# A change to a kernel

A Trainium2 kernel in raw Bass. Each change is traced through the code before it is run; then its result is given, and at the end why.

## The inputs

From the reference program:

~~~python
kernel_name = 'mk_hybrid_d1_jaxref_r8_8fa225'
~~~

The reference program's inputs, by name, type and shape:

~~~text
L0_attn_a_hidden_states: float32 [4, 512, 128]
L0_attn_a_ln1_g: float32 [128]
L0_attn_a_ln1_b: float32 [128]
L0_attn_a_wq: float32 [128, 128]
L0_attn_a_bq: float32 [128]
L0_attn_a_wk: float32 [128, 128]
L0_attn_a_bk: float32 [128]
L0_attn_a_wv: float32 [128, 128]
L0_attn_a_bv: float32 [128]
L0_attn_a_wproj: float32 [128, 128]
L0_attn_a_bproj: float32 [128]
L0_attn_a_ln2_g: float32 [128]
L0_attn_a_ln2_b: float32 [128]
L0_attn_a_w1: float32 [128, 512]
L0_attn_a_b1: float32 [512]
L0_attn_a_w2: float32 [512, 128]
L0_attn_a_b2: float32 [128]
L0_attn_b_Wq: float32 [128, 128]
L0_attn_b_bq: float32 [128]
L0_attn_b_Wk: float32 [128, 128]
L0_attn_b_bk: float32 [128]
L0_attn_b_Wv: float32 [128, 128]
L0_attn_b_bv: float32 [128]
L0_attn_b_Wo: float32 [128, 128]
L0_attn_b_bo: float32 [128]
L0_ffn_W1: float32 [8, 512, 128]
L0_ffn_W2: float32 [8, 128, 512]
L0_ffn_Wr: float32 [8, 128]
~~~

## The kernel

This version passes the check below. Parts that the changes do not touch are left out, as marked.

~~~python
from contextlib import ExitStack
import numpy as np
import concourse.bass as bass
from concourse import mybir
F32 = mybir.dt.float32
BF16 = mybir.dt.bfloat16
ALU = mybir.AluOpType
ACT = mybir.ActivationFunctionType
AXX = mybir.AxisListType.X
P = 128
B, S, D = 4, 512, 128
NT = B * S // P
TB = S // P
EPS = 1e-5
NH, HD, WIN = 16, 8, 64
STEP = WIN // 2
PAD = WIN // 4
SP_ = S + 2 * PAD
HALF = SP_ // 2
NG = 4
PIECES = 4
NPAIR = NH // 2
UNITS = [(k, odd) for k in range(TB) for odd in range(2)]
C0 = [P * k + STEP * odd for k, odd in UNITS]
NU = len(UNITS)
VW = HD + 1
SCALE_A = float(HD) ** -0.5
NW = (S - P) // (P // 2) + 1
SCALE_B = float(1.0 / np.sqrt(8))
NE, DFF = 8, 512
KF = DFF // P
DA = 4 * D
FA = DA // P
COLS = {}
# ... lines 35 to 37 left out
NC_ = sum(w for _, w in COLS.values())
PRIMED = {
# ... lines 40 to 72 left out
class Steps:
    def __init__(self, eng, sem, per, base=0):
        self.eng, self.sem, self.per, self.base, self.n = eng, sem, per, base, 0
    def begin(self, turn):
        self.turn, self.n = turn, 0
    def did(self, ins):
        ins.then_inc(self.sem, 1)
        self.n += 1
    def settle(self):
        self.eng.wait_ge(self.sem, self.turn * self.per + self.base + self.n)
    def end(self):
        assert self.n == self.per, (self.sem, self.n)
def program(nc, a, out):
    ctx = ExitStack()
    with ctx:
        def sb(name, shape, dt=F32):
            return ctx.enter_context(nc.sbuf_tensor(name, shape, dt))
        def sem(name):
            return ctx.enter_context(nc.semaphore(name))
        PS = ctx.enter_context(nc.psum_tensor("PS", [P, 8, 512], F32))
        X = sb("X", [P, NT, D])
        CST = sb("CST", [P, NC_])
        def cst(name):
            o, w = COLS[name]
            return CST[:, o:o + w]
        ident = cst("ident")
        WQ, WK, WV = sb("WQ", [P, D]), sb("WK", [P, D]), sb("WV", [P, D])
        WP, WVP = sb("WP", [64, 2, D]), sb("WVP", [P, D])
        W1A, W2A = sb("W1A", [P, DA]), sb("W2A", [P, FA, D])
        COLA = sb("COLA", [P, 4])
        B1A = sb("B1A", [P, FA])
        ROWS = sb("ROWS", [1, 5, D])
        BVA = sb("BVA", [64, 2])
        WQB, WKB, WVB, WOB = (sb(n, [P, D]) for n in ("WQB", "WKB", "WVB", "WOB"))
        COLB = sb("COLB", [P, 3])
        WRN, WRT = sb("WRN", [NE, D]), sb("WRT", [P, NE])
        W1R, W2R = sb("W1R", [P, NE * KF, D]), sb("W2R", [P, NE, DFF])
        WA = sb("WA", [P, 2, NE, DFF], BF16)
        WB = sb("WB", [P, 2, NE, KF, D], BF16)
        ONES = sb("ONES", [1, P])
# ... lines 113 to 116 left out
        BIASROW = sb("BIASROW", [1, 2, D])
        ST6, T3, MV = sb("ST6", [P, NT, 6]), sb("T3", [P, 4, NT]), sb("MV", [P, NT, 2])
        SM, VE, NHALF = sb("SM", [P, 4, NT]), sb("VE", [P, NT]), sb("NHALF", [P, NT])
        XN, XZ, HZ = (sb(n, [P, TB, D]) for n in ("XN", "XZ", "HZ"))
        XT = sb("XT", [P, SP_])
        QF = sb("QF", [P, 4, HALF])
        HI = sb("HI", [P, 2, HALF], BF16)
        QK = sb("QK", [P, 2, NG, SP_], BF16)
        QKM = sb("QKM", [P, 2, NG, 4, SP_], BF16)
        VB = sb("VB", [P, NU, 2, NPAIR, 2, 2, VW], BF16)
        NM = sb("NM", [P, 2, NH])
        R = sb("R", [P, 2, NH, WIN], BF16)
        PH, PL = sb("PH", [P, 2, NH * WIN], BF16), sb("PL", [P, 2, NH * WIN], BF16)
        PF = sb("PF", [P, 2, NH * WIN])
        DEN = sb("DEN", [P, 2, 2, NPAIR])
        C = sb("C", [P, 2, 2, NPAIR * HD])
        CTE, CTO = sb("CTE", [64, 2, SP_]), sb("CTO", [64, 2, SP_])
        RES2, HT = sb("RES2", [P, TB, D]), sb("HT", [P, S])
        H1 = sb("H1", [P, FA, S])
        FT = QK[:].rearrange("p m g c -> p (m g c)").bitcast(F32)[:, 0:B * S].rearrange("p (c s) -> p c s", s=S)
        FH, FL = (QKM[:, i].rearrange("p g h c -> p (g h c)")[:, 0:NT * P] for i in range(2))
        PR, PRE = sb("PR", [P, NT, NE]), sb("PRE", [P, NT, NE])
        CAND, TOP = (PF[:, i, 0:3 * NT * NE].rearrange("p (r j e) -> p r j e", j=NT, e=NE) for i in range(2))
        REST, SE = sb("REST", [P, NT, NE]), sb("SE", [P, NT, NE])
        GS = sb("GS", [P, 6, NT])
        GATE = sb("GATE", [P, NT, NE])
        XR = [W1R[:, NE * KF - NT + TB * c:NE * KF - NT + TB * c + TB, :] for c in range(B - 1)] + [XZ[:]]
        HF = W1R[:].rearrange("p (c k a) d -> p c k (a d)", c=2, k=KF)
        HH, HL = (W2R[:, 4 * i:4 * i + 4, :].bitcast(BF16).rearrange("p (c a) (g s) -> p c (a g) s", c=2, s=S)
                  for i in range(2))
        XBT, QB, KB, OT = (H1[:, i, :] for i in range(4))
        window = "p (w c) -> p w c"
        VN, PN, PT = (x.rearrange(window, c=P)[:, 0:NW, :] for x in
                      (PH[:].rearrange("p k c -> p (k c)").bitcast(F32), PF[:, 0, :], PF[:, 1, :]))
        BM, BS = sb("BM", [P, 2, NW]), sb("BS", [P, 2, NW])
        s = {n: sem(n) for n in (
            "ld_const", "ld_x", "ld_x_rest", "ld_qk", "ld_attn", "ld_router", "ld_w1", "ld_w2", "ld_rows",
            "pool_consts", "qk_weights", "qkm_zero", "ones_ready", "nhalf_ready", "bias_ps", "bias_ready",
            "bias_row_ps", "bias_row",
            "wt_ps", "wt_hi", "wt_lo", "wr_ps", "wr_ready",
            "a_steps", "p_steps", "h_steps", "h_var", "h_rstd", "a_xz", "a_xt_ps", "a_xt", "a_qk_ps", "a_qf", "a_qk", "a_mask",
            "a_v_ps", "a_vh", "a_vl", "a_s", "a_nm", "a_r", "a_st", "a_ph", "a_pf", "a_pl",
            "a_o", "a_c", "a_ct_ps", "a_ct", "a_proj_ps", "a_pl_pool", "a_res2", "a_hz", "a_ht_ps",
            "a_ht", "a_h_ps", "a_h1", "a_y_ps", "a_x",
            "f_steps", "f_xz", "f_xt_ps", "f_ft", "f_fl", "f_lg_ps", "f_lg", "f_gate", "f_exp", "a_var", "a_rstd", "f_var", "f_rstd", "b_var", "b_rstd",
            "f_z", "f_hf", "f_hh", "f_hl", "f_y", "f_x",
            "b_steps", "b_in_steps", "b_xz", "b_xt_ps", "b_xt", "b_qk_ps", "b_qk", "b_s", "b_m", "b_p", "b_pn",
            "b_pt_ps", "b_pt", "b_v_ps", "b_v", "b_o", "b_ot", "b_y_ps", "b_x",
            "out_done")}
        ctx.enter_context(nc.allow_non_contiguous_dma(reason="small columns of biases"))
        block = ctx.enter_context(nc.Block())
        @block.sync
        def _(sp):
            def load(dst, src, name):
                sp.dma_start(dst, src).then_inc(s[name], 16)
            xv = a["x"].rearrange("b (t p) d -> p (b t) d", p=P)
            col = "(p o) -> p o"
            row = "(o d) -> o d"
            load(X[:, 0:TB, :], xv[:, 0:TB, :], "ld_x")
# ... lines 176 to 200 left out
        LD_QK, LD_ROWS, LD_ATTN = 16 * 6, 16 * 10, 16 * 8
# ... lines 202 to 207 left out
            def rstd(k, name, n, c=TB, o=0):
                pool.wait_ge(s[name + "_var"], n)
                nc.gpsimd.tensor_tensor(SM[:, k, o:o + c], VE[:, o:o + c], NHALF[:, o:o + c], ALU.pow) \
                    .then_inc(s[name + "_rstd"], 1)
# ... lines 212 to 231 left out
            def unit_bias(turn, u):
                buf = u % 2
                pool.wait_ge(s["a_nm"], 1 + turn * 2 * NU + 2 * u + 2)
                if u >= 2:
                    pool.wait_ge(s["a_st"], 1 + turn * 2 * NU + 2 * (u - 1))
                else:
                    pool.wait_ge(s["a_st"], 1 + turn * 2 * NU)
                nc.gpsimd.tensor_tensor(
                    R[:, buf], NM[:, buf].unsqueeze(2).to_broadcast([P, NH, WIN]),
                    I64B[:].unsqueeze(1).to_broadcast([P, NH, WIN]), ALU.mult).then_inc(s["a_r"], 1)
            def probabilities_lo(b, u):
                pool.wait_ge(s["a_pf"], 1 + b * 2 * NU + 2 * u + 2)
                half = slice(512, 1024)
                nc.gpsimd.tensor_tensor(PL[:, u % 2, half], PF[:, u % 2, half], PH[:, u % 2, half], ALU.subtract) \
                    .then_inc(s["a_pl_pool"], 1)
            def units(b, last=False):
                for t in range(NU + 1):
                    if t < NU:
                        unit_bias(b, t)
                    if t:
                        probabilities_lo(b, t - 1)
                    if not last and t == 4:
                        rstd(0, "a", b * 2 + 3)
                    if not last and t == 5:
                        rstd(1, "a", b * 2 + 4)
# ... lines 257 to 269 left out
        FIRST_BANKS = (5, (4, 5) * 8)
        LATER_BANKS = (0, (1, 0) * 2 + (4, 5) * 6)
        EARLY = 4
        XT_BANK = ((4, 5, 4, 6), (6, 4, 5, 6))
        POOL_CONSTS, QK_WEIGHTS = 8, 8
        NWT = 2 * NE
        @block.tensor
        def _(pe):
# ... lines 278 to 280 left out
            def tr(dst, src, n=P):
                return nc.tensor.transpose(dst, src, ident[0:n, 0:n])
            def transpose_weights(i):
                e, second = i % NE, i // NE
                if e == 0:
                    pe.wait_ge(s["ld_w2" if second else "ld_w1"], 16)
                if i >= 4:
                    pe.wait_ge(s["wt_lo"], i - 3)
                for k in range(KF):
                    src = W2R[:, e, k * P:k * P + P] if second else W1R[:, e * KF + k, :]
                    last = tr(PS[:, i % 4, k * P:k * P + P], src)
                last.then_inc(s["wt_ps"], 1)
            def x_t(b, banks):
                pe.wait_ge(s["a_xz"], (b + 1) * TB)
                pe.wait_ge(s["a_nm"], 1 + b * 2 * NU)
                for j in range(TB):
                    last = tr(PS[:, banks[0], j * P:j * P + P], XZ[:, j, :])
                last.then_inc(s["a_xt_ps"], 1)
            def project_qk(b, blocks, banks):
                for n in blocks:
                    if n == 0:
                        pe.wait_ge(s["a_xt"], (b + 1) * 3)
                    if n == EARLY:
                        pe.wait_ge(s["a_c"], 1 + b * 2 * NU)
                    if n >= 2:
                        pe.wait_ge(s["a_qf"], b * 16 + n - 1)
                    m, g, h = n // 8, n // 2 % 4, n % 2
                    mm(PS[:, banks[1][n], 0:HALF], WQK3[:, m, g, :], XT[:, h * HALF:(h + 1) * HALF],
                       start=True, stop=True).then_inc(s["a_qk_ps"], 1)
            def units(b, steps, last=False):
                def scores(u):
                    for k in range(2):
                        pe.wait_ge(s["a_nm"], 1 + b * 2 * NU + max(0, 2 * u + k - 1) if u else b * 2 * NU)
                        for g in (2 * k, 2 * k + 1):
                            for w in range(2):
                                c = C0[u] + WIN * w
                                o = PS[64 * w:64 * w + 64, k, (g % 2) * 256:(g % 2) * 256 + 256]
                                last = mm(o, QK[:, 0, g, c:c + WIN], QKM[:, 1, g, :, c:c + WIN],
                                          start=g % 2 == 0, stop=g % 2 == 1, skip_group_check=True)
                        last.then_inc(s["a_s"], 1)
                def values(u):
                    if u:
                        pe.wait_ge(s["a_vl"], b * 2 * NU + 2 * u)
                    mm(PS[:, 6, 0:D], XT[:, C0[u]:C0[u] + P], WVP[:], start=True, stop=True) \
                        .then_inc(s["a_v_ps"], 1)
                def scores_t(u):
                    pe.wait_ge(s["a_r"], 1 + b * NU + u + 1)
                    for k in range(2):
                        pe.wait_ge(s["a_pf"], 1 + b * 2 * NU + (2 * (u - 1) + k + 1 if u else 0))
                        mm(PS[:, 2 + k, :], WONEB[:], R[:, u % 2, 8 * k:8 * k + 8, :], start=True, stop=False,
                           skip_group_check=True)
# ... lines 332 to 338 left out
                def weighted(u):
# ... lines 340 to 342 left out
                    pe.wait_ge(s["a_vl"], b * 2 * NU + 2 * u + 2)
                    pe.wait_ge(s["a_c"], 1 + b * 2 * NU + (2 * (u - 1) if u >= 2 else 0))
                    n = 4 * VW
                    for p in range(NPAIR):
# ... lines 347 to 353 left out
                def context_t(u):
                    pe.wait_ge(s["a_c"], 1 + b * 2 * NU + 2 * (u + 1))
                    pe.wait_ge(s["a_ct"], 1 + b * 2 * NU + 2 * u)
                    if u == 0:
                        pe.wait_ge(s["a_res2"], 1 + b)
                    tr(PS[:, 7, 0:P], C[:, u % 2].rearrange("q w c -> q (w c)")).then_inc(s["a_ct_ps"], 1)
# ... lines 360 to 376 left out
            def project(b):
                pe.wait_ge(s["a_ct"], 1 + (b + 1) * 2 * NU)
                for j in range(TB):
                    o = PS[:, 6, j * D:j * D + D]
                    mm(o, ONES[:], BIASROW[:, 0, :], start=True, stop=False)
                    for hh in range(2):
                        for ct in (CTE, CTO):
                            last = mm(o, ct[:, hh, PAD + j * P:PAD + j * P + P], WP[:, hh, :], start=False,
                                      stop=hh == 1 and ct is CTO)
                last.then_inc(s["a_proj_ps"], 1)
            def h_t(b):
                pe.wait_ge(s["a_hz"], (b + 1) * TB)
                for j in range(TB):
                    last = tr(PS[:, 7, j * P:j * P + P], HZ[:, j, :])
                last.then_inc(s["a_ht_ps"], 1)
            def hidden_a(b, f):
                if f == 0:
                    pe.wait_ge(s["a_ht"], b + 1)
                mm(PS[:, f, :], W1A[:, f * P:f * P + P], HT[:], start=True, stop=True).then_inc(s["a_h_ps"], 1)
            def output_a(b, tiles):
                pe.wait_ge(s["a_h1"], (b + 1) * FA)
                for j in tiles:
                    o = PS[:, 7, j * D:j * D + D]
                    mm(o, ONES[:], ROWS[:, 3, :], start=True, stop=False)
                    for k in range(FA):
                        last = mm(o, H1[:, k, j * P:j * P + P], W2A[:, k, :], start=False, stop=k == FA - 1)
                if j == TB - 1:
                    last.then_inc(s["a_y_ps"], 1)
            def route_x_t(f, c):
                pe.wait_ge(s["f_xz"], f * NT + (c + 1) * TB)
                if c >= 2:
                    pe.wait_ge(s["f_fl"], f * B + 1)
                for j in range(TB):
                    last = tr(PS[:, XT_BANK[f][c], j * P:j * P + P], XR[c][:, j, :])
                last.then_inc(s["f_xt_ps"], 1)
            def experts(f):
                def hidden(e, c, blocks=range(KF)):
                    i = f * NE * B + e * B + c
                    for k in blocks:
                        if isinstance(e, int) and e == 0 and c == 0:
                            pe.wait_ge(s["f_hh"], 1 + f * NE * B * KF)
                        else:
                            pe.wait_ge(s["f_hh"], 1 + i * KF - KF + k + 1)
                        o = PS[:, k, :]
                        wh, wl = WA[:, 0, e, k * P:k * P + P], WA[:, 1, e, k * P:k * P + P]
                        xh, xl = FH[:, c * S:c * S + S], FL[:, c * S:c * S + S]
                        mm(o, wh, xh, start=True, stop=False)
                        mm(o, wh, xl, start=False, stop=False)
                        mm(o, wl, xh, start=False, stop=True).then_inc(s["f_z"], 1)
                def outputs(e, c):
                    i = f * NE * B + e * B + c
                    pe.wait_ge(s["f_hl"], (i + 1) * KF)
                    pe.wait_ge(s["f_x"], i + 1)
                    for j in range(TB):
                        o = PS[:, 4 + c % 2, j * D:j * D + D]
                        for k in range(KF):
                            hh, hl = HH[:, c % 2, k, j * P:j * P + P], HL[:, c % 2, k, j * P:j * P + P]
                            mm(o, hh, WB[:, 0, e, k, :], start=k == 0, stop=False)
                            mm(o, hh, WB[:, 1, e, k, :], start=False, stop=False)
                            last = mm(o, hl, WB[:, 0, e, k, :], start=False, stop=k == KF - 1)
                    last.then_inc(s["f_y"], 1)
                def logits(c):
                    pe.wait_ge(s["f_ft"], f * B + c + 1)
                    for j in range(TB):
                        t = c * TB + j
                        last = mm(PS[:, 7, t * NE:t * NE + NE], FT[:, c, j * P:j * P + P], WRT[:], start=True,
                                  stop=True)
                    if c == B - 1:
                        last.then_inc(s["f_lg_ps"], 1)
                pe.wait_ge(s["f_fl"], f * B + 1)
                hidden(0, 0)
                if f:
                    route_x_t(f, 2)
                pe.wait_ge(s["f_fl"], f * B + 2)
                pe.wait_ge(s["b_x"], 1 + B) if f else pe.wait_ge(s["a_res2"], 1 + B)
                for k in range(KF):
                    hidden(0, 1, (k,))
                    if k < B - 1:
                        logits(k)
                route_x_t(f, B - 1)
                pe.wait_ge(s["f_fl"], f * B + 3)
                outputs(0, 0)
                logits(B - 1)
                hidden(0, 2)
                pe.wait_ge(s["f_fl"], (f + 1) * B)
                with pe.Fori(0, NE - 1) as e:
                    for c in range(B):
                        outputs(e if c < B - 1 else e + 1, (c + 1) % B)
                        hidden(e if c < B - 3 else e + 1, (c + 3) % B)
                outputs(NE - 1, 1)
                hidden(NE - 1, B - 1)
                for c in range(2, B):
                    outputs(NE - 1, c)
# ... lines 470 to 491 left out
            units(0, (0, 1))
            with pe.Fori(0, B - 1) as b:
                units(b, range(2, NU + 3))
                project_qk(b + 1, (4, 5), LATER_BANKS)
# ... lines 496 to 510 left out
            project(B - 1)
            route_x_t(0, 0)
            h_t(B - 1)
            for f in range(FA):
                hidden_a(B - 1, f)
            route_x_t(0, 1)
            route_x_t(0, 2)
            output_a(B - 1, range(TB))
            experts(0)
            def at(w):
                return w // 4, slice(w % 4 * P, w % 4 * P + P)
            def b_x_t(b):
                pe.wait_ge(s["b_xz"], (b + 1) * TB)
                for j in range(TB):
                    last = tr(PS[:, 6, j * P:j * P + P], XZ[:, j, :])
                last.then_inc(s["b_xt_ps"], 1)
            def b_qk(b):
                pe.wait_ge(s["b_xt"], b + 1)
                pe.wait_ge(s["b_x"], b + 1 if isinstance(b, int) else b)
                mm(PS[:, 7, :], WQB[:], XBT, start=True, stop=True).then_inc(s["b_qk_ps"], 1)
                mm(PS[:, 6, :], WKB[:], XBT, start=True, stop=True).then_inc(s["b_qk_ps"], 1)
            def b_scores(b):
                pe.wait_ge(s["b_qk"], (b + 1) * 2)
                for w in range(NW):
                    c = w * P // 2
                    i, cols = at(w)
                    ins = mm(PS[:, i, cols], QB[:, c:c + P], KB[:, c:c + P], start=True, stop=True)
                    if w in (3, NW - 1):
                        ins.then_inc(s["b_s"], 1)
                for w in range(NW):
                    c = w * P // 2
                    i, cols = at(w)
                    ins = mm(PS[:, 2 + i, cols], XBT[:, c:c + P], WVB[:], start=True, stop=True)
                    if w in (3, NW - 1):
                        ins.then_inc(s["b_v_ps"], 1)
            def b_p_t(b):
                for w in range(NW):
                    i, cols = at(w)
                    if w in (0, 4):
                        pe.wait_ge(s["b_pn"], b * 2 + i + 1)
                    ins = tr(PS[:, i, cols], PN[:, w, :])
                    if w in (3, NW - 1):
                        ins.then_inc(s["b_pt_ps"], 1)
            def b_weighted(b):
                pe.wait_ge(s["b_v"], (b + 1) * 2)
                for w in range(NW):
                    if w in (0, 4):
                        pe.wait_ge(s["b_pt"], b * 2 + w // 4 + 1)
                    c = w // 2 * P
                    last = mm(PS[:, 4 + w % 2, c:c + P], VN[:, w, :], PT[:, w, :], start=True, stop=True)
                last.then_inc(s["b_o"], 1)
            def b_output(b):
                pe.wait_ge(s["b_ot"], b + 1)
                for j in range(TB):
                    o = PS[:, 7, j * D:j * D + D]
                    mm(o, ONES[:], BIASROW[:, 1, :], start=True, stop=False)
                    last = mm(o, OT[:, j * P:j * P + P], WOB[:], start=False, stop=True)
                last.then_inc(s["b_y_ps"], 1)
            pe.wait_ge(s["f_x"], 2 + NE * B)
            b_x_t(0)
            b_qk(0)
            with pe.Fori(0, B - 1) as b:
                b_scores(b)
                b_p_t(b)
                b_x_t(b + 1)
                b_weighted(b)
                b_qk(b + 1)
                pe.wait_ge(s["b_qk"], (b + 1) * 2 + 1)
                b_output(b)
            b_scores(B - 1)
            b_p_t(B - 1)
            route_x_t(1, 0)
            b_weighted(B - 1)
            b_output(B - 1)
            route_x_t(1, 1)
            experts(1)
        @block.scalar
        def _(act):
            fn = nc.scalar.activation
            for name in PRIMED["scalar"]:
                act.sem_inc(s[name], 1)
            act.wait_ge(s["ld_qk"], LD_QK)
            for dst, src, name in ((W1R, a["W1"].rearrange("e (k p) d -> p (e k) d", p=P), "ld_w1"),
                                   (W2R, a["W2"].rearrange("e d f -> d e f"), "ld_w2"), (WRN, a["Wr"], "ld_router")):
                act.dma_start(dst[:], src).then_inc(s[name], 16)
            def weights_hi(i):
                e, second = i % NE, i // NE
                act.wait_ge(s["wt_ps"], i + 1)
                o = WB[:, 0, e].rearrange("p k d -> p (k d)") if second else WA[:, 0, e, :]
                fn(o, PS[:, i % 4, :], ACT.Copy).then_inc(s["wt_hi"], 1)
            def x_t(b, banks):
                act.wait_ge(s["a_xt_ps"], b + 1)
                for dst, src, w in ((PAD, 0, S), (0, 0, PAD), (PAD + S, S - PAD, PAD)):
                    fn(XT[:, dst:dst + w], PS[:, banks[0], src:src + w], ACT.Identity, scale=COLA[:, 0:1],
                       bias=COLA[:, 1:2]).then_inc(s["a_xt"], 1)
            def qk_out(b, blocks, banks):
                for n in blocks:
                    m, g = n // 8, n // 2 % 4
                    act.wait_ge(s["a_qk_ps"], b * 16 + n + 1)
                    act.wait_ge(s["a_qk"], 1 + b * 16 + (n - 3 if n >= 4 else 0))
                    fn(QF[:, n % 4, :], PS[:, banks[1][n], 0:HALF], ACT.Identity,
                       scale=SCALE_A if m == 0 else 1.0, bias=BQK3[:, m, g:g + 1]).then_inc(s["a_qf"], 1)
            def units(b, steps, last=False):
                def values_hi(u):
                    act.wait_ge(s["a_v_ps"], b * NU + u + 1)
                    for w in range(2):
                        rows = slice(64 * w, 64 * w + 64)
                        fn(VB[rows, u, 0, :, :, w, 0:HD].rearrange("q p h d -> q (p h) d"),
                           PS[rows, 6, 0:D].rearrange("q (c d) -> q c d", d=HD), ACT.Copy,
                           scale=cst("valid")[rows, u:u + 1]).then_inc(s["a_vh"], 1)
                def exponentials(u):
                    buf = u % 2
                    act.wait_ge(s["a_o"], 1 + b * NU + (u - 1 if u >= 2 else 0))
                    for k in range(2):
                        act.wait_ge(s["a_st"], 1 + b * 2 * NU + 2 * u + k + 1)
                        half = slice(512 * k, 512 * k + 512)
                        fn(PH[:, buf, half], PS[:, 2 + k, :], ACT.Exp).then_inc(s["a_ph"], 1)
                        fn(PF[:, buf, half], PS[:, 2 + k, :], ACT.Exp).then_inc(s["a_pf"], 1)
                def context_out(u):
                    k, odd = UNITS[u]
                    act.wait_ge(s["a_ct_ps"], 1 + b * NU + u + 1)
                    for w in range(2):
                        c = C0[u] + WIN * w
                        fn((CTO if odd else CTE)[:, :, c:c + WIN],
                           PS[64 * w:64 * w + 64, 7, 0:P].rearrange("c (h q) -> c h q", h=2), ACT.Copy) \
                            .then_inc(s["a_ct"], 1)
# ... lines 637 to 650 left out
            def h_t(b):
                act.wait_ge(s["a_ht_ps"], b + 1)
                fn(HT[:], PS[:, 7, :], ACT.Identity, scale=COLA[:, 2:3], bias=COLA[:, 3:4]).then_inc(s["a_ht"], 1)
            def gelu(b, k):
                act.wait_ge(s["a_h_ps"], b * FA + k + 1)
                fn(H1[:, k, :], PS[:, k, :], ACT.Gelu, bias=B1A[:, k:k + 1]).then_inc(s["a_h1"], 1)
            def route_x_t(f, c):
                act.wait_ge(s["f_xt_ps"], f * B + c + 1)
                fn(FH[:, c * S:c * S + S], PS[:, XT_BANK[f][c], :], ACT.Copy)
                fn(FT[:, c, :], PS[:, XT_BANK[f][c], :], ACT.Copy).then_inc(s["f_ft"], 1)
# ... lines 661 to 671 left out
            units(0, (0, 1))
            with act.Fori(0, B - 1) as b:
                units(b, range(2, NU + 3))
                qk_out(b + 1, range(4, 7), LATER_BANKS)
# ... lines 676 to 681 left out
            units(B - 1, range(2, NU + 3), last=True)
            route_x_t(0, 0)
            h_t(B - 1)
            for k in range(FA):
                gelu(B - 1, k)
            route_x_t(0, 1)
            route_x_t(0, 2)
            def experts(f):
                def silu(e, c, blocks=range(KF)):
                    i = f * NE * B + e * B + c
                    for k in blocks:
                        act.wait_ge(s["f_z"], i * KF + k + 1)
                        if isinstance(e, int) and e == 0 and c < 2:
                            act.wait_ge(s["f_y"], f * NE * B)
                        else:
                            act.wait_ge(s["f_y"], i - 1)
                        fn(HF[:, c % 2, k, :], PS[:, k, :], ACT.Silu).then_inc(s["f_hf"], 1)
                        fn(HH[:, c % 2, k, :], PS[:, k, :], ACT.Silu).then_inc(s["f_hh"], 1)
                silu(0, 0)
                if f:
                    route_x_t(f, 2)
                silu(0, 1, (0, 1))
                route_x_t(f, B - 1)
                silu(0, 1, (2, 3))
                act.wait_ge(s["f_lg"], f + 1)
                fn(PRE[:], PR[:], ACT.Exp).then_inc(s["f_exp"], 1)
                with act.Fori(0, NE - 1) as e:
                    for c in range(B):
                        silu(e if c < B - 2 else e + 1, (c + 2) % B)
                for c in range(2):
                    silu(NE - 1, c + 2)
            experts(0)
            def b_x_t(b):
                act.wait_ge(s["b_xt_ps"], b + 1)
                fn(XBT, PS[:, 6, :], ACT.Copy).then_inc(s["b_xt"], 1)
            def b_qk(b):
                for m, (dst, bank) in enumerate(((QB, 7), (KB, 6))):
                    act.wait_ge(s["b_qk_ps"], b * 2 + m + 1)
                    fn(dst, PS[:, bank, :], ACT.Identity, bias=COLB[:, m:m + 1]).then_inc(s["b_qk"], 1)
            halves = (slice(0, 4), slice(4, NW))
            def copy_windows(dst, bank, ws, name):
                n = P * (ws.stop - ws.start)
                fn(dst[:, ws, :], PS[:, bank, 0:n].rearrange("p (w c) -> p w c", c=P), ACT.Copy).then_inc(s[name], 1)
            def b_softmax(b):
                act.wait_ge(s["b_m"], b + 1)
                for w in range(NW):
                    cols = slice(w % 4 * P, w % 4 * P + P)
                    fn(PN[:, w, :], PS[:, w // 4, cols], ACT.Exp, scale=SCALE_B, bias=BM[:, 1, w:w + 1],
                       accum_out=BS[:, 0, w:w + 1]).then_inc(s["b_p"], 1)
                for i, ws in enumerate(halves):
                    act.wait_ge(s["b_v_ps"], b * 2 + i + 1)
                    copy_windows(VN, 2 + i, ws, "b_v")
            def b_p_t(b):
                for i, ws in enumerate(halves):
                    act.wait_ge(s["b_pt_ps"], b * 2 + i + 1)
                    copy_windows(PT, i, ws, "b_pt")
            b_x_t(0)
            b_qk(0)
            with act.Fori(0, B - 1) as b:
                b_softmax(b)
                b_p_t(b)
                b_x_t(b + 1)
                b_qk(b + 1)
            b_softmax(B - 1)
            b_p_t(B - 1)
            route_x_t(1, 0)
            route_x_t(1, 1)
            experts(1)
        @block.vector
        def _(dve):
            v = nc.vector
            for name in PRIMED["vector"]:
                dve.sem_inc(s[name], 1)
            dve.sem_inc(s["f_x"], 2)
            def weights_lo(i):
                e, second = i % NE, i // NE
                dve.wait_ge(s["wt_hi"], i + 1)
                hi, lo = (WB[:, c, e].rearrange("p k d -> p (k d)") if second else WA[:, c, e, :] for c in range(2))
                v.tensor_tensor(lo, PS[:, i % 4, :], hi, ALU.subtract).then_inc(s["wt_lo"], 1)
            def variance(st, tile, var, c=TB, o=0):
                at = slice(o, o + c)
                for j in range(c):
                    st.did(v.bn_stats(ST6[:, o + j, :], tile(j)))
                st.settle()
                st.did(v.tensor_tensor(T3[:, 0, at], ST6[:, at, 1], ST6[:, at, 4], ALU.add))
                st.did(v.tensor_tensor(T3[:, 1, at], ST6[:, at, 1], ST6[:, at, 4], ALU.subtract))
                st.did(v.tensor_tensor(T3[:, 2, at], ST6[:, at, 2], ST6[:, at, 5], ALU.add))
                st.settle()
                st.did(v.tensor_scalar(MV[:, at, 0], T3[:, 0, at], 0.5, None, ALU.mult))
                st.did(v.scalar_tensor_tensor(T3[:, 3, at], T3[:, 1, at], 0.25, T3[:, 1, at], ALU.mult, ALU.mult))
                st.settle()
                st.did(v.scalar_tensor_tensor(MV[:, at, 1], T3[:, 2, at], 1.0 / D, T3[:, 3, at], ALU.mult, ALU.add))
                st.settle()
                v.tensor_scalar(VE[:, at], MV[:, at, 1], EPS, None, ALU.add).then_inc(s[var], 1)
            def stats(st, tile, var, n, c=TB):
                variance(st, tile, var, c)
                dve.wait_ge(s[var.replace("var", "rstd")], n)
            def normalise(dst, tile, r, name, c=TB, o=0):
                for j in range(c):
                    v.tensor_scalar(dst[:, j, :], tile(j), MV[:, o + j, 0:1], SM[:, r, o + j:o + j + 1],
                                    ALU.subtract, ALU.mult).then_inc(s[name], 1)
            ps = Steps(dve, s["p_steps"], TB + 6 + 3 + TB + 16)
            st = Steps(dve, s["a_steps"], 3 * NU)
            hs = Steps(dve, s["h_steps"], 1 + TB + 6)
            def input_variance(b):
                ps.begin(b)
                variance(ps, lambda j: X[:, TB * b + j, :], "a_var")
            def input_second_variance(b):
                dve.wait_ge(s["a_rstd"], b * 2 + 1)
                ps.did(v.tensor_tensor(SM[:, 1, 0:TB], MV[:, 0:TB, 1], SM[:, 0, 0:TB], ALU.mult))
                ps.settle()
                ps.did(v.tensor_tensor(SM[:, 2, 0:TB], SM[:, 1, 0:TB], SM[:, 0, 0:TB], ALU.mult))
                ps.settle()
                v.tensor_scalar(VE[:, 0:TB], SM[:, 2, 0:TB], EPS, None, ALU.add).then_inc(s["a_var"], 1)
            def input_normalised(b):
                dve.wait_ge(s["a_rstd"], b * 2 + 2)
                ps.did(v.tensor_tensor(SM[:, 3, 0:TB], SM[:, 1, 0:TB], SM[:, 0, 0:TB], ALU.mult))
                ps.settle()
                normalise(XZ, lambda j: X[:, TB * b + j, :], 3, "a_xz")
            def input_once_normalised(b):
                for j in range(TB):
                    ps.did(v.tensor_scalar(XN[:, j, :], X[:, TB * b + j, :], MV[:, j, 0:1], SM[:, 0, j:j + 1],
                                           ALU.subtract, ALU.mult))
            def split_qk(b, n):
                m, g, h = n // 8, n // 2 % 4, n % 2
                cols = slice(h * HALF, (h + 1) * HALF)
                dve.wait_ge(s["a_qf"], b * 16 + n + 1)
                ps.did(v.tensor_copy(HI[:, n % 2, :], QF[:, n % 4, :]))
                ps.settle()
                v.scalar_tensor_tensor(QK[:, m, g, cols], HI[:, n % 2, :], cst("mk" if m else "mq"),
                                       QF[:, n % 4, :], ALU.mult, ALU.add).then_inc(s["a_qk"], 1)
            def one_head(b, m):
                dve.wait_ge(s["a_qk"], 1 + b * 16 + 8 * (m + 1))
                for i in range(4):
                    rows = slice(32 * i, 32 * i + 32)
                    v.tensor_copy(QKM[rows, m, :, i, :], QK[rows, m, :, :]).then_inc(s["a_mask"], 1)
            def units(b, steps, last=False):
                def maxima(u):
                    for k in range(2):
                        dve.wait_ge(s["a_s"], b * 2 * NU + 2 * u + k + 1)
                        dve.wait_ge(s["a_r"], 1 + b * NU + (u - 1 if u >= 2 else 0))
                        v.tensor_reduce(NM[:, u % 2, 8 * k:8 * k + 8],
                                        PS[:, k, :].rearrange("q (h c) -> q h c", c=WIN), op=ALU.max, axis=AXX,
                                        negate=True).then_inc(s["a_nm"], 1)
                def values_lo(u):
                    dve.wait_ge(s["a_vh"], b * 2 * NU + 2 * u + 2)
                    for w in range(2):
                        rows = slice(64 * w, 64 * w + 64)
                        hi, lo = (VB[rows, u, i, :, :, w, 0:HD].rearrange("q p h d -> q (p h) d") for i in range(2))
                        v.scalar_tensor_tensor(lo, PS[rows, 6, 0:D].rearrange("q (c d) -> q c d", d=HD),
                                               cst("valid")[rows, u:u + 1], hi, ALU.mult, ALU.subtract) \
                            .then_inc(s["a_vl"], 1)
                def probabilities_lo(u):
                    half = slice(0, 512)
                    dve.wait_ge(s["a_pf"], 1 + b * 2 * NU + 2 * u + 1)
                    v.tensor_tensor(PL[:, u % 2, half], PF[:, u % 2, half], PH[:, u % 2, half], ALU.subtract) \
                        .then_inc(s["a_pl"], 1)
                def normalised(u):
                    buf = u % 2
                    dve.wait_ge(s["a_o"], 1 + b * NU + u + 1)
                    dve.wait_ge(s["a_ct_ps"], 1 + b * NU + (u - 1 if u >= 2 else 0))
                    def o(hh):
                        return PS[64 * hh:64 * hh + 64, 4 + buf, 0:4 * VW * NPAIR].rearrange(
                            "q (p h w v) -> q h w p v", p=NPAIR, h=2, w=2)[:, hh]
# ... lines 846 to 876 left out
            def residual(b):
                dve.wait_ge(s["a_proj_ps"], 1 + b + 1)
                hs.begin(b)
                hs.did(v.tensor_tensor(RES2[:], PS[:, 6, :].rearrange("p (j d) -> p j d", d=D), XN[:], ALU.add))
                hs.settle()
                variance(hs, res, "h_var", o=TB)
                hs.end()
            def residual_normalised(b):
                dve.wait_ge(s["h_rstd"], b + 1)
                normalise(HZ, res, 0, "a_hz", o=TB)
            def output_a(b):
                dve.wait_ge(s["a_y_ps"], b + 1)
                xs = X[:, bass.ds(TB * b, TB), :]
                v.tensor_tensor(RES2[:], PS[:, 7, :].rearrange("p (j d) -> p j d", d=D), RES2[:], ALU.add) \
                    .then_inc(s["a_res2"], 1)
                dve.wait_ge(s["a_res2"], 1 + b + 1)
                v.tensor_tensor(xs, xs, RES2[:], ALU.add).then_inc(s["a_x"], 1)
            fs = Steps(dve, s["f_steps"], B * (TB + 6) + 14)
            def route_variance(f, c):
                if c == 0:
                    fs.begin(f)
                variance(fs, lambda j: X[:, TB * c + j, :], "f_var", o=TB * c)
            def route_normalised(f, c):
                dve.wait_ge(s["f_rstd"], f * B + c + 1)
                normalise(XR[c], lambda j: X[:, TB * c + j, :], 0, "f_xz", o=TB * c)
            def route_x_lo(f, c):
                dve.wait_ge(s["f_ft"], f * B + c + 1)
                cols = slice(S * c, S * c + S)
                v.tensor_tensor(FL[:, cols], PS[:, XT_BANK[f][c], :], FH[:, cols], ALU.subtract) \
                    .then_inc(s["f_fl"], 1)
# ... lines 907 to 964 left out
            def experts(f):
                def gates():
# ... lines 967 to 975 left out
                    def lowest(r, ks):
                        fs.settle()
                        fs.did(v.tensor_reduce(GS[:, ks, :], CAND[:, r], op=ALU.max, axis=AXX))
                        fs.settle()
                        fs.did(v.tensor_tensor(TOP[:, r], CAND[:, r], over(ks), ALU.is_equal))
                        fs.settle()
                    fs.did(v.scalar_tensor_tensor(CAND[:, 0], PR[:], 0.0, order, ALU.is_equal, ALU.mult))
                    lowest(0, 1)
                    fs.did(v.scalar_tensor_tensor(REST[:], TOP[:, 0], -3.0e38, PR[:], ALU.mult, ALU.add))
                    fs.settle()
                    fs.did(v.tensor_reduce(GS[:, 2, :], REST[:], op=ALU.max, axis=AXX))
                    fs.settle()
                    fs.did(v.tensor_tensor(SE[:], REST[:], over(2), ALU.is_equal))
                    fs.settle()
                    fs.did(v.tensor_tensor(CAND[:, 1], SE[:], order, ALU.mult))
                    lowest(1, 3)
                    fs.did(v.tensor_tensor(TOP[:, 2], TOP[:, 0], TOP[:, 1], ALU.add))
                    fs.settle()
                    dve.wait_ge(s["f_exp"], f + 1)
                    fs.did(v.tensor_tensor(SE[:], TOP[:, 2], PRE[:], ALU.mult))
                    fs.settle()
                    fs.did(v.tensor_reduce(GS[:, 4, :], SE[:], op=ALU.add, axis=AXX))
                    fs.settle()
                    fs.did(v.reciprocal(GS[:, 5, :], GS[:, 4, :]))
                    fs.settle()
                    v.tensor_tensor(GATE[:], SE[:], over(5), ALU.mult) \
                        .then_inc(s["f_gate"], 1)
                    fs.end()
                def hidden_lo(e, c, blocks=range(KF)):
                    i = f * NE * B + e * B + c
                    for k in blocks:
                        dve.wait_ge(s["f_hh"], 1 + i * KF + k + 1)
                        v.tensor_tensor(HL[:, c % 2, k, :], HF[:, c % 2, k, :], HH[:, c % 2, k, :], ALU.subtract) \
                            .then_inc(s["f_hl"], 1)
                def combine(e, c):
                    i = f * NE * B + e * B + c
                    dve.wait_ge(s["f_y"], i + 1)
                    for j in range(TB):
                        t = c * TB + j
                        last = v.scalar_tensor_tensor(X[:, t, :], PS[:, 4 + c % 2, j * D:j * D + D], GATE[:, t, gate_col(e)],
                                                      X[:, t, :], ALU.mult, ALU.add)
                    last.then_inc(s["f_x"], 1)
                def gate_col(e):
                    return bass.ds(e, 1)
                route_variance(f, B - 1)
                if f:
                    route_x_lo(f, 1)
                else:
                    hidden_lo(0, 0, (0, 1))
                route_normalised(f, B - 1)
                hidden_lo(0, 0, range(KF) if f else (2, 3))
                if f:
                    route_x_lo(f, 2)
# ... lines 1029 to 1032 left out
                dve.wait_ge(s["f_gate"], f + 1)
                with dve.Fori(0, NE - 1) as e:
                    for c in range(B):
                        combine(e, c)
                        hidden_lo(e if c < B - 2 else e + 1, (c + 2) % B)
                for c in range(B):
                    combine(NE - 1, c)
                    if c < B - 2:
                        hidden_lo(NE - 1, c + 2)
                dve.wait_ge(s["f_x"], 2 + NE * B * (f + 1))
            experts(0)
            bi = Steps(dve, s["b_in_steps"], TB + 6)
            bs = Steps(dve, s["b_steps"], 2 + 2 + 1)
            def b_variance(b):
                bi.begin(b)
                variance(bi, lambda j: X[:, TB * b + j, :], "b_var")
                bi.end()
            def b_normalised(b):
                dve.wait_ge(s["b_rstd"], b + 1)
                normalise(XZ, lambda j: X[:, TB * b + j, :], 0, "b_xz")
            halves = (slice(0, 4), slice(4, NW))
            def b_max(b):
                bs.begin(b)
                for i, ws in enumerate(halves):
                    dve.wait_ge(s["b_s"], b * 2 + i + 1)
                    n = P * (ws.stop - ws.start)
                    bs.did(v.tensor_reduce(BM[:, 0, ws], PS[:, i, 0:n].rearrange("p (w c) -> p w c", c=P), op=ALU.max,
                                           axis=AXX, negate=True))
                bs.settle()
                v.tensor_scalar(BM[:, 1, :], BM[:, 0, :], SCALE_B, None, ALU.mult).then_inc(s["b_m"], 1)
            def b_divide(b):
                dve.wait_ge(s["b_p"], (b + 1) * NW)
                bs.did(v.reciprocal(BS[:, 1, :], BS[:, 0, :]))
                bs.settle()
                bs.did(v.tensor_tensor(BS[:, 1, :], BS[:, 1, :], cst("cnt"), ALU.mult))
                bs.settle()
                for ws in halves:
                    n = ws.stop - ws.start
                    v.tensor_tensor(PN[:, ws, :], PN[:, ws, :], BS[:, 1, ws].unsqueeze(2).to_broadcast([P, n, P]),
                                    ALU.mult).then_inc(s["b_pn"], 1)
            def b_context(b):
                dve.wait_ge(s["b_o"], b + 1)
                bs.did(v.tensor_copy(OT, PS[:, 4, :]))
                bs.settle()
                mid = slice(P // 2, S - P // 2)
                v.tensor_tensor(OT[:, mid], OT[:, mid], PS[:, 5, 0:S - P], ALU.add).then_inc(s["b_ot"], 1)
                bs.end()
            def b_output(b):
                dve.wait_ge(s["b_y_ps"], b + 1)
                xs = X[:, bass.ds(TB * b, TB), :]
                v.tensor_tensor(xs, PS[:, 7, :].rearrange("p (j d) -> p j d", d=D), xs, ALU.add).then_inc(s["b_x"], 1)
            b_variance(0)
            b_normalised(0)
            with dve.Fori(0, B - 1) as b:
                b_max(b)
                b_variance(b + 1)
                b_divide(b)
                b_normalised(b + 1)
                b_context(b)
                b_output(b)
            dve.wait_ge(s["b_x"], B)
            route_variance(1, 0)
            b_max(B - 1)
            route_normalised(1, 0)
            route_variance(1, 1)
            b_divide(B - 1)
            route_normalised(1, 1)
            route_variance(1, 2)
            b_context(B - 1)
            route_normalised(1, 2)
            route_x_lo(1, 0)
            b_output(B - 1)
            dve.wait_ge(s["b_x"], 1 + B)
            experts(1)
PREFIX = {"a": "L0_attn_a_", "b": "L0_attn_b_", "f": "L0_ffn_"}
INPUTS = [("x", "L0_attn_a_hidden_states")] \
# ... lines 1109 to 1112 left out
def kernel(**inputs):
    import concourse.bacc as bacc
    from concourse.bass_utils import run_bass_kernel_spmd
    nc = bacc.Bacc("TRN2", target_bir_lowering=False, num_devices=1)
    arrays, args = {}, {}
    for name, given in INPUTS:
        arr = np.ascontiguousarray(inputs[given])
        arrays["in_" + name] = arr
        args[name] = nc.dram_tensor("in_" + name, arr.shape, F32, kind="ExternalInput").ap()
    arrays["in_cst"] = constants()
    args["cst"] = nc.dram_tensor("in_cst", (P, NC_), F32, kind="ExternalInput").ap()
    out = nc.dram_tensor("out", (B, S, D), F32, kind="ExternalOutput").ap()
# ... lines 1125 to 1128 left out
~~~

## The check

Each version is built for the chip and then run in the instruction-level simulator with its race detector on. The run must end, and the outputs must be finite and agree with the reference within bounds. A version can fail by a data race, a semaphore race, a deadlock, NaN or inf, wrong values, a read of memory that it has not written, or a refusal by the build. The simulator fills memory that was never written with NaN and refuses most reads of bytes that still belong to an earlier tile.

## Change 1, to the kernel above

~~~diff
--- before.py
+++ after.py
@@ -160,7 +160,7 @@
             "a_ht", "a_h_ps", "a_h1", "a_y_ps", "a_x",
             "f_steps", "f_xz", "f_xt_ps", "f_ft", "f_fl", "f_lg_ps", "f_lg", "f_gate", "f_exp", "a_var", "a_rstd", "f_var", "f_rstd", "b_var", "b_rstd",
             "f_z", "f_hf", "f_hh", "f_hl", "f_y", "f_x",
-            "b_steps", "b_in_steps", "b_xz", "b_xt_ps", "b_xt", "b_qk_ps", "b_qk", "b_s", "b_m", "b_p", "b_pn",
+            "b_max_steps", "b_steps", "b_in_steps", "b_xz", "b_xt_ps", "b_xt", "b_qk_ps", "b_qk", "b_s", "b_m", "b_p", "b_pn",
             "b_pt_ps", "b_pt", "b_v_ps", "b_v", "b_o", "b_ot", "b_y_ps", "b_x",
             "out_done")}
         ctx.enter_context(nc.allow_non_contiguous_dma(reason="small columns of biases"))
@@ -526,7 +526,6 @@
                 last.then_inc(s["b_xt_ps"], 1)
             def b_qk(b):
                 pe.wait_ge(s["b_xt"], b + 1)
-                pe.wait_ge(s["b_x"], b + 1 if isinstance(b, int) else b)
                 mm(PS[:, 7, :], WQB[:], XBT, start=True, stop=True).then_inc(s["b_qk_ps"], 1)
                 mm(PS[:, 6, :], WKB[:], XBT, start=True, stop=True).then_inc(s["b_qk_ps"], 1)
             def b_scores(b):
@@ -537,6 +536,7 @@
                     ins = mm(PS[:, i, cols], QB[:, c:c + P], KB[:, c:c + P], start=True, stop=True)
                     if w in (3, NW - 1):
                         ins.then_inc(s["b_s"], 1)
+            def b_values(b):
                 for w in range(NW):
                     c = w * P // 2
                     i, cols = at(w)
@@ -569,17 +569,19 @@
             pe.wait_ge(s["f_x"], 2 + NE * B)
             b_x_t(0)
             b_qk(0)
+            b_scores(0)
+            b_values(0)
             with pe.Fori(0, B - 1) as b:
-                b_scores(b)
+                b_x_t(b + 1)
+                pe.wait_ge(s["b_x"], 1 + b)
+                b_qk(b + 1)
                 b_p_t(b)
-                b_x_t(b + 1)
                 b_weighted(b)
-                b_qk(b + 1)
-                pe.wait_ge(s["b_qk"], (b + 1) * 2 + 1)
+                b_scores(b + 1)
                 b_output(b)
-            b_scores(B - 1)
+                b_values(b + 1)
+            route_x_t(1, 0)
             b_p_t(B - 1)
-            route_x_t(1, 0)
             b_weighted(B - 1)
             b_output(B - 1)
             route_x_t(1, 1)
@@ -728,6 +730,7 @@
                     cols = slice(w % 4 * P, w % 4 * P + P)
                     fn(PN[:, w, :], PS[:, w // 4, cols], ACT.Exp, scale=SCALE_B, bias=BM[:, 1, w:w + 1],
                        accum_out=BS[:, 0, w:w + 1]).then_inc(s["b_p"], 1)
+            def b_values(b):
                 for i, ws in enumerate(halves):
                     act.wait_ge(s["b_v_ps"], b * 2 + i + 1)
                     copy_windows(VN, 2 + i, ws, "b_v")
@@ -739,10 +742,12 @@
             b_qk(0)
             with act.Fori(0, B - 1) as b:
                 b_softmax(b)
+                b_x_t(b + 1)
+                b_values(b)
+                b_qk(b + 1)
                 b_p_t(b)
-                b_x_t(b + 1)
-                b_qk(b + 1)
             b_softmax(B - 1)
+            b_values(B - 1)
             b_p_t(B - 1)
             route_x_t(1, 0)
             route_x_t(1, 1)
@@ -1042,7 +1047,8 @@
                 dve.wait_ge(s["f_x"], 2 + NE * B * (f + 1))
             experts(0)
             bi = Steps(dve, s["b_in_steps"], TB + 6)
-            bs = Steps(dve, s["b_steps"], 2 + 2 + 1)
+            bm = Steps(dve, s["b_max_steps"], 2)
+            bs = Steps(dve, s["b_steps"], 2 + 1)
             def b_variance(b):
                 bi.begin(b)
                 variance(bi, lambda j: X[:, TB * b + j, :], "b_var")
@@ -1052,15 +1058,17 @@
                 normalise(XZ, lambda j: X[:, TB * b + j, :], 0, "b_xz")
             halves = (slice(0, 4), slice(4, NW))
             def b_max(b):
-                bs.begin(b)
+                bm.begin(b)
                 for i, ws in enumerate(halves):
                     dve.wait_ge(s["b_s"], b * 2 + i + 1)
                     n = P * (ws.stop - ws.start)
-                    bs.did(v.tensor_reduce(BM[:, 0, ws], PS[:, i, 0:n].rearrange("p (w c) -> p w c", c=P), op=ALU.max,
+                    bm.did(v.tensor_reduce(BM[:, 0, ws], PS[:, i, 0:n].rearrange("p (w c) -> p w c", c=P), op=ALU.max,
                                            axis=AXX, negate=True))
-                bs.settle()
+                bm.settle()
                 v.tensor_scalar(BM[:, 1, :], BM[:, 0, :], SCALE_B, None, ALU.mult).then_inc(s["b_m"], 1)
+                bm.end()
             def b_divide(b):
+                bs.begin(b)
                 dve.wait_ge(s["b_p"], (b + 1) * NW)
                 bs.did(v.reciprocal(BS[:, 1, :], BS[:, 0, :]))
                 bs.settle()
@@ -1083,16 +1091,20 @@
                 v.tensor_tensor(xs, PS[:, 7, :].rearrange("p (j d) -> p j d", d=D), xs, ALU.add).then_inc(s["b_x"], 1)
             b_variance(0)
             b_normalised(0)
-            with dve.Fori(0, B - 1) as b:
-                b_max(b)
-                b_variance(b + 1)
+            b_variance(1)
+            b_max(0)
+            def b_turn(b, ahead):
+                b_normalised(b + 1)
                 b_divide(b)
-                b_normalised(b + 1)
+                ahead()
                 b_context(b)
+                b_max(b + 1)
                 b_output(b)
+            with dve.Fori(0, B - 2) as b:
+                b_turn(b, lambda: b_variance(b + 2))
+            dve.wait_ge(s["b_x"], 1 + B - 2)
+            b_turn(B - 2, lambda: route_variance(1, 0))
             dve.wait_ge(s["b_x"], B)
-            route_variance(1, 0)
-            b_max(B - 1)
             route_normalised(1, 0)
             route_variance(1, 1)
             b_divide(B - 1)
~~~

### Trace

1. The diff in order.
 - Semaphore list: one new name, `b_max_steps`.
 - PE `b_qk`: loses its `b_x` wait (banks 7, 6).
 - PE `b_scores`: split, with the WVB matmuls (banks 2, 3) becoming `b_values`.
 - PE loop: scores(0) and values(0) are hoisted. A turn is now x_t(b+1), wait `b_x` >= 1+b, qk(b+1), p_t(b), weighted(b), scores(b+1), output(b), values(b+1). The wait on `b_qk` >= (b+1)*2+1 is removed, and `route_x_t(1, 0)` precedes `b_p_t(B - 1)`.
 - ACT: `b_values` is split from `b_softmax`, and a turn is softmax(b), x_t(b+1), values(b), qk(b+1), p_t(b).
 - DVE: `bm` (per 2) and `bs` (per 3) replace the old `bs` (per 5).
 - DVE loop: variance(1) and max(0) are hoisted. `b_turn` is normalised(b+1), divide(b), ahead, context(b), max(b+1), output(b). Turns 0 and 1 run in the Fori. Turn 2 is peeled with `route_variance(1, 0)` ahead, behind a wait `b_x` >= 3.

2. Semaphore budget. The printed list holds about 100 names and becomes about 101. The Trainium skill's overview gives 256 per NeuronCore, so there is room.

3. Step counters. `b_max` does two `bm.did`, settles at turn*2+2, and `bm.end()` sees n=2. Turns 0, 1, 2, 3 each run once. `bs` gets reciprocal and multiply in divide, then the copy in context, so n=3 at `bs.end()`. For turn 1 the settles wait for 4, 5, 6, with 3 left by turn 0. b_max(b+1) no longer adds to `b_steps`, and it runs after `b_context(b)` has closed the turn. `bi` runs turns 0, 1, then 2, 3 from b+2, ten steps each. `fs.begin(1)` is still called once, before route_variance(1, 1). The asserts hold.

4. Is `b_x` still counted properly? Old code waited `b_x` >= B after three outputs and >= 1+B after four, so one increment is primed. At b=0 the PE waits for 1, which is met; at b=1 for 2, so output(0) is done; at b=2 for 3. The old expression `b_qk(b + 1)` with a loop value waited for b+1, the same number. The integer call `b_qk(0)` waited for 1, the primed value only, so removing it loses no order.

5. Bank 7. qk(b+1) writes Q there after DVE output(b-1) has read it (step 4). output(b) writes it next. The removed wait guarded ACT's read of Q, but `b_scores(b + 1)` sits before output(b) and waits `b_qk` >= (b+2)*2, which is stronger. After the loop, output(3) follows `b_ot` >= 4, and DVE increments that after its output(2) in its FIFO queue.

6. Bank 6. x_t(1) writes it after scores(0) waited `b_qk` >= 2, so ACT had read K(0). qk(b+1) overwrites the transpose after `b_xt` >= b+2. x_t(b+2) follows scores(b+1), which waited for both copies. The moved `route_x_t(1, 0)` uses XT_BANK[1][0]=6: scores(3) waited `b_qk` >= 8, so the bank is free. Its next writer, route chunk 3, waits `f_fl` >= 5, after the DVE read.

7. Banks 0 and 1. Does scores(b+1) overwrite the transposed probabilities too early? weighted(b) waits `b_pt` for both halves just before, and those are ACT's copies. p_t(b) waits `b_pn`, which follows `b_p` >= (b+1)*NW, so softmax has read the scores. DVE max(b+1) reads under `b_s`; while it reads bank 0 the PE may write bank 1, a different bank.

8. Banks 2 and 3. values(b+1) is behind weighted(b), which waited `b_v` >= 2(b+1). Banks 4 and 5: weighted(b+1) is behind output(b), which waited `b_ot` >= b+1, so context has read both. `route_x_t(1, 1)` on bank 4 is behind output(3).

9. SBUF buffers on ACT.
 - XBT: ACT x_t(b+1) overwrites it while PE values(b) reads it? ACT waits `b_xt_ps` >= b+2, from transposes issued after values(b). The skill's TensorE page says matmuls complete in program order, so the reads are over.
 - QB and KB: rewritten under `b_qk_ps` of b+1, issued after scores(b).
 - VN: rewritten under `b_v_ps` of values(b+1), after weighted(b).
 - PT: rewritten under `b_pt_ps` of p_t(b+1), after weighted(b).
 - PN: softmax(b+1) follows ACT's own p_t(b), which waited `b_pt_ps`.
 - BS[:, 0]: softmax(b+1) waits `b_m` >= b+2, incremented after divide(b).
 - BM: max(b+1) writes after divide(b) saw all of `b_p`.

10. OT. context(b+1) writes under `b_o` >= b+2, and PE output(b) precedes that matmul. XZ: normalised(b+1) follows max(b), whose `b_s` implies x_t(b) was read and copied.

11. Early variance. normalised(0) is now directly followed by variance(1), which rewrites MV, and whose `b_var` lets Pool rewrite SM. Do the normalise reads come first? DVE is strict FIFO, and variance settles on its bn_stats, issued after the normalises, before touching MV. `b_var` is incremented later still. Passing code already lets one later increment stand for earlier instructions of a queue: `combine` attaches `f_x` only to the fourth. VE is rewritten only after `b_rstd` >= 1 showed Pool's read was over. The same holds for variance(b+2), after normalised(b+1) waited `b_rstd` >= b+2. This closes.

12. route_variance(1, 0) in turn 2 reads X tiles 0..3, written by output(0). The wait `b_x` >= 3 covers outputs 0 and 1. It rewrites MV, T3 and VE columns 0:4, last used by variance(3) and normalised(3), both earlier in the queue, with Pool's VE read covered by `b_rstd` >= 4. route_variance(1, 1) reads tiles 4..7 after `b_x` >= 4.

13. Deadlock, turn 0. Max(0) needs scores(0). PE x_t(1) needs normalised(1), at the start of turn 0. ACT softmax(0) needs max(0), then x_t(1), values(0), qk(1) all have PE producers already issued. PE p_t(0) needs divide(0); ACT p_t(0) follows, then weighted(0), context(0), scores(1), max(1). PE output(0) needs `b_ot`, and DVE output(0) gives `b_x`=2. Turn 1 asks for exactly 2 on the PE.
 Last turn: PE output(2) and values(3) are issued before route_x_t(1, 0), which waits on route_normalised(1, 0). That needs only `b_x` >= 4 and `f_rstd`, so no cycle. ACT reaches route_x_t(1, 0) after p_t(3), while the PE continues without it. Pool's rstd calls for b and f are left out; the DVE still emits four `b_var`, then `f_var`, in the same order.

14. Operands. No instruction gains a new operand kind; `b + 2` as an index has the form of the old `b + 1`. No SBUF growth.

15. Weighing. No fault is found. The riskiest new access is the MV and SM rewrite straight after normalised, closed by the bn_stats settle `st.settle()` and the FIFO queue. Next is bank 7 in output(b), closed by `pe.wait_ge(s["b_qk"], (b + 1) * 2)` inside scores(b+1). The unseen Pool lines leave a small doubt. The forecast is a pass.

Verdict before the run: it passes the check (chance of passing: 91 in 100).

### Result

The version passed the check.

## Why change 1 passed

A near version failed with a data race:

~~~text
RaceCondition: Single-core race (core 0)
READ(BS) without proper synchronization with prior op WRITE(BS) which is DVE instruction #1065, but this READ is only synchronized with DVE instructions through #1059.
Prior Instruction I-5569 : DVE Reciprocal wait:S[b_p]>=R[DVE_tmp_5566] out=[dt.float32@BS_set+7:[[14, 128], [1, 7]]] in=[dt.float32@BS_set:[[14, 128], [1, 7]]]  update:S[b_steps]++1
Current Instruction I-5571 : DVE TensorTensor wait:S[b_steps]>=3 out=[dt.float32@BS_set+7:[[14, 128], [1, 7]]] in=[dt.float32@BS_set+7:[[14, 128], [1, 7]], dt.float32@CST_set+362:[[377, 128], [1, 7]]] op=AluOpType.mult  update:S[b_steps]++1
~~~

From that version to this one:

~~~diff
--- before.py
+++ after.py
@@ -161,5 +161,5 @@
             "f_steps", "f_xz", "f_xt_ps", "f_ft", "f_fl", "f_lg_ps", "f_lg", "f_gate", "f_exp", "a_var", "a_rstd", "f_var", "f_rstd", "b_var", "b_rstd",
             "f_z", "f_hf", "f_hh", "f_hl", "f_y", "f_x",
-            "b_steps", "b_in_steps", "b_xz", "b_xt_ps", "b_xt", "b_qk_ps", "b_qk", "b_s", "b_m", "b_p", "b_pn",
+            "b_max_steps", "b_steps", "b_in_steps", "b_xz", "b_xt_ps", "b_xt", "b_qk_ps", "b_qk", "b_s", "b_m", "b_p", "b_pn",
             "b_pt_ps", "b_pt", "b_v_ps", "b_v", "b_o", "b_ot", "b_y_ps", "b_x",
             "out_done")}
@@ -1048,5 +1048,6 @@
             experts(0)
             bi = Steps(dve, s["b_in_steps"], TB + 6)
-            bs = Steps(dve, s["b_steps"], 2 + 2 + 1)
+            bm = Steps(dve, s["b_max_steps"], 2)
+            bs = Steps(dve, s["b_steps"], 2 + 1)
             def b_variance(b):
                 bi.begin(b)
@@ -1058,13 +1059,15 @@
             halves = (slice(0, 4), slice(4, NW))
             def b_max(b):
-                bs.begin(b)
+                bm.begin(b)
                 for i, ws in enumerate(halves):
                     dve.wait_ge(s["b_s"], b * 2 + i + 1)
                     n = P * (ws.stop - ws.start)
-                    bs.did(v.tensor_reduce(BM[:, 0, ws], PS[:, i, 0:n].rearrange("p (w c) -> p w c", c=P), op=ALU.max,
+                    bm.did(v.tensor_reduce(BM[:, 0, ws], PS[:, i, 0:n].rearrange("p (w c) -> p w c", c=P), op=ALU.max,
                                            axis=AXX, negate=True))
-                bs.settle()
+                bm.settle()
                 v.tensor_scalar(BM[:, 1, :], BM[:, 0, :], SCALE_B, None, ALU.mult).then_inc(s["b_m"], 1)
+                bm.end()
             def b_divide(b):
+                bs.begin(b)
                 dve.wait_ge(s["b_p"], (b + 1) * NW)
                 bs.did(v.reciprocal(BS[:, 1, :], BS[:, 0, :]))
~~~

The easiest place to break was the step target once `b_max(b + 1)` moved between `b_context(b)` and the next `b_divide`. `Steps.begin` stores a turn when the code is built, and the Fori body is built once. In this version `b_divide` calls `bs.begin(b)` itself, so its settles wait for b*3+1 and b*3+2, and context's for b*3+3. `b_max` keeps its own turn in `bm` on `b_max_steps`.

The near version has only `bs`, with five steps a turn, begun in `b_max`. When `b_turn` is built for the loop, the stored turn is the literal 0 from `b_max(0)`, so the settle after the reciprocal is fixed at 0*5+3. The message prints it: `wait:S[b_steps]>=3`. On trip 0 that is right, because the two maxima give 2 and the reciprocal 3. Before the reciprocal of trip 1 the counter already stands at 5+2=7, and 8 is needed, so the multiply may read `BS` before I-5569 has written it. The trip is likely 1, since the message does not name it.

The deciding rule is the message's demand for a synchronised read. The Trainium skill's VectorE page agrees: the DRAIN does not make a same-engine read-after-write safe.

The trace in hindsight. Step 3 decided the real risk. It recounts three `bs` steps a turn and waits 4, 5, 6 for turn 1, and says that `b_max(b+1)` no longer adds to `b_steps`. It does not say why the targets follow the loop, namely that `bs.begin(b)` now stands in `b_divide` and the body is built once. Step 15 ranks the MV and SM rewrite as riskiest, while the near version broke at the `BS` read. The pass settles, for the simulator, the doubt in steps 13 and 15 over Pool's left-out rstd calls. A run on the chip: not run.

To carry over. When a software-pipelining change moves a block that begins a shared step counter across the loop boundary, check which turn value each later settle holds when the loop body is built, and compute its target for the second trip.
